# A change to a kernel

A Trainium2 kernel in raw Bass. Each change is traced through the code before it is run; then its result is given, and at the end why.

## The inputs

The reference program's inputs, by name, type and shape:

~~~text
L0_attn_x: float32 [8, 1024, 256]
L0_attn_w_attn: float32 [256, 768]
L0_attn_w_proj: float32 [256, 256]
L0_ffn_router_weight: float32 [64, 256]
L0_ffn_expert_bias: float32 [64]
L0_ffn_w1: float32 [64, 256, 128]
L0_ffn_w2: float32 [64, 128, 256]
L0_ffn_sw1: float32 [512, 256]
L0_ffn_sw2: float32 [256, 512]
L1_attn_W_qkv: float32 [256, 768]
L1_attn_b_qkv: float32 [768]
L1_attn_W_out: float32 [256, 256]
L1_attn_b_out: float32 [256]
L1_ffn_router_w: float32 [256, 8]
L1_ffn_router_bias: float32 []
L1_ffn_gate_w: float32 [8, 256, 128]
L1_ffn_up_w: float32 [8, 256, 128]
L1_ffn_down_w: float32 [8, 128, 256]
L1_ffn_s_gate_w: float32 [256, 512]
L1_ffn_s_up_w: float32 [256, 512]
L1_ffn_s_down_w: float32 [512, 256]
~~~

## The kernel

This version passes the check below. Parts that the changes do not touch are left out, as marked.

~~~python
import concourse.bass as bass
from concourse import mybir
from contextlib import ExitStack
fp32 = mybir.dt.float32
f32r = mybir.dt.float32r
bf16 = mybir.dt.bfloat16
u32 = mybir.dt.uint32
i32 = mybir.dt.int32
ALU = mybir.AluOpType
ACT = mybir.ActivationFunctionType
AX = mybir.AxisListType
B, T, C = 8, 1024, 256
N = B * T
NH, HD = 16, 16
P = 128
KC = C // P
BLK = 512
TPB = BLK // P
NBLK = N // BLK
GH = 4
NG = NH // GH
VW = HD + 1
KB = T // P
E0, K0, F0, SF0 = 64, 6, 128, 512
CAP = 2 * ((512 * K0 + E0 - 1) // E0)
# ... lines 26 to 28 left out
def take(eng, *pairs):
    for sem, n in pairs:
        eng.sem_inc(sem, -n)
class Phase:
    def __init__(self, nc, name):
        self.nc, self.name, self.ctx, self.sems = nc, name, ExitStack(), []
    def sb(self, name, shape, dt=fp32):
        return self.ctx.enter_context(self.nc.sbuf_tensor(f"{self.name}_{name}", shape, dt))
    def ps(self, name, shape, dt=fp32):
        return self.ctx.enter_context(self.nc.psum_tensor(f"{self.name}_{name}", shape, dt))
    def sem(self, name):
        self.sems.append(self.nc.alloc_semaphore(f"{self.name}_{name}"))
        return self.sems[-1]
# ... lines 42 to 47 left out
def phase_qkv(nc, x_d, w_d, qh_d, ql_d, kh_d, kl_d, v_d):
    with Phase(nc, "qkv") as ph:
# ... lines 50 to 65 left out
        tp = ph.ps("tp", [P, KC, BLK])
        qk = ph.ps("qk", [P, 4, BLK])
        vp = ph.ps("vp", [P, 2, 2, C])
# ... lines 69 to 71 left out
        consts = ph.sem("consts")
# ... lines 73 to 95 left out
        with nc.Block() as block:
            @block.sync
            def _(e):
                e.dma_start(wf[:], w_d).then_inc(w_loaded, 16)
                def load(b, j):
                    e.dma_start(x[:, j], x_v[b, j]).then_inc(x_loaded[j], 16)
# ... lines 102 to 113 left out
                for j in range(2):
                    load(0, j)
                with e.Fori(0, B - 1) as b:
                    for j in range(2):
                        e.wait_ge(x_free, 1)
                        load(b + 1, j)
# ... lines 120 to 124 left out
            def _(e):
                e.memset(mhalf[:], -0.5)
                e.memset(vo[:].rearrange("p j t h d -> p (j t h) d")[:, :, HD:VW], 1.0).then_inc(consts, 1)
                e.memset(ident[:], 0.0).then_inc(consts, 1)
                e.wait_ge(consts, 2)
                e.affine_select(out=ident[:], in_=ident[:], compare_op=ALU.not_equal, fill=1.0, base=0,
                                pattern=[[-1, P]], channel_multiplier=1).then_inc(w_split, 1)
                with e.Fori(0, B):
# ... lines 133 to 137 left out
            def _(e):
# ... lines 139 to 144 left out
                with e.Fori(0, B):
# ... lines 146 to 167 left out
            def _(e):
# ... lines 169 to 171 left out
                e.wait_ge(consts, 1)
                with e.Fori(0, B):
                    for j in range(2):
                        e.wait_ge(xt_ready, 1)
                        e.wait_ge(xhl_free, 1)
                        e.activation(xh[:], tp[:], ACT.Copy).then_inc(xh_ready, 1)
                        e.wait_ge(stored[j], STORES)
                        for c in range(4):
                            e.wait_ge(qk_ready, c + 1)
                            e.activation(oh[:, j, c], qk[:, c], ACT.Copy).then_inc(qkh_ready, 1)
                        for m in range(2):
                            e.wait_ge(v_ready, m + 1)
                            e.activation(vo[:, j, 2 * m:2 * m + 2, :, 0:HD],
                                         vp[:, m].rearrange("p t (h d) -> p t h d", d=HD),
                                         ACT.Copy).then_inc(v_out, 1)
# ... lines 187 to 190 left out
            def _(e):
# ... lines 192 to 194 left out
                with e.Fori(0, 2 * B):
                    for t in range(TPB):
                        e.wait_ge(xn_ready, t + 1)
                        for k in range(KC):
                            i = e.transpose(tp[:, k, t * P:(t + 1) * P], xn[:, t, k * P:(k + 1) * P], ident[:])
                    i.then_inc(xt_ready, 1)
                    e.wait_ge(xhl_ready, 1)
                    for c in range(4):
                        e.wait_ge(qk_free, c + 1)
                        terms = [(wa, xa, k) for k in range(KC) for wa, xa in ((wh, xh), (wh, xl), (wl, xh))]
                        for n, (wa, xa, k) in enumerate(terms):
                            i = e.matmul(qk[:, c], wa[:, k, c * P:(c + 1) * P], xa[:, k],
                                         start=n == 0, stop=n == len(terms) - 1)
                        i.then_inc(qk_ready, 1)
                    e.wait_ge(v_free, 1)
                    for t in range(TPB):
                        terms = [(xa, wa, k) for k in range(KC) for xa, wa in ((xh, wh), (xh, wl), (xl, wh))]
                        for n, (xa, wa, k) in enumerate(terms):
                            i = e.matmul(vp[:, t // 2, t % 2], xa[:, k, t * P:(t + 1) * P], wa[:, k, 2 * C:3 * C],
                                         start=n == 0, stop=n == len(terms) - 1)
                        if t == 1:
                            i.then_inc(v_ready, 1)
                        if t == TPB - 1:
                            i.then_inc(xhl_free, 1)
                            e.drain().then_inc(v_ready, 1)
                    take(e, (xn_ready, TPB), (xhl_ready, 1), (qk_free, 4), (v_free, 1))
# ... lines 221 to 243 stand in the diff
        stack_loaded = [ph.sem(f"stack_loaded{j}") for j in range(NBUF)]
        m_scores = ph.sem("m_scores")
        m_free = ph.sem("m_free")
        pieces_done = ph.sem("pieces_done")
        max_ready = ph.sem("max_ready")
        maxt_ready = ph.sem("maxt_ready")
        nmt_ready = ph.sem("nmt_ready")
        mrow_loaded = ph.sem("mrow_loaded")
# ... lines 252 to 281 stand in the diff
        o_rows = o_d.rearrange("(g p) (h t) -> g h p t", p=P, h=2)
        with nc.Block() as block:
            @block.sync
            def _(e):
                def maxima_row(j):
                    return qs[SR:SR + 1, j].bitcast(fp32).rearrange("o h (k p) -> o (h k) p", p=P)
                def load(g, j):
                    for name, dst, parts in (("qh", qs, (0, 1)), ("ql", qs, (2, 3)),
                                             ("kh", ks, (0, 2)), ("kl", ks, (1, 3))):
                        for r in parts:
                            e.dma_start(dst[r * HD:(r + 1) * HD, j].bitcast(fp32), src_rows[name][g]
                                        ).then_inc(stack_loaded[j], 16)
                    e.dma_start(vs[:, j], v_rows[g]).then_inc(stack_loaded[j], 16)
                    e.dma_start(maxima_row(j), zero[:]).then_inc(stack_loaded[j], 16)
                def row(j):
# ... lines 297 to 466 stand in the diff
    def __call__(self, ins):
        ins.then_inc(self.sem, 1)
        self.n += 1
        self.eng.wait_ge(self.sem, self.n)
    def settle(self):
        self(self.eng.drain())
    def close(self):
        take(self.eng, (self.sem, self.n))
        self.n = 0
def identity(e, step, ident):
    step(e.memset(ident[:], 0.0))
    step(e.affine_select(out=ident[:], in_=ident[:], compare_op=ALU.not_equal, fill=1.0, base=0,
                         pattern=[[-1, ident.shape[0]]], channel_multiplier=1))
def split_weights(e, step, wf, wh, wl):
    step(e.tensor_copy(wh[:], wf[:]))
    step(e.tensor_tensor(wl[:], wf[:], wh[:].bitcast(fp32), ALU.subtract))
def parts3(ah, al, bh, bl):
    return ((ah, bh), (ah, bl), (al, bh))
def product(e, out, lhs, rhs, n_k, first=True, last=True, **kw):
    terms = [(a(k), b(k)) for k in range(n_k) for a, b in parts3(lhs[0], lhs[1], rhs[0], rhs[1])]
    for n, (a, b) in enumerate(terms):
        i = e.matmul(out, a, b, start=first and n == 0, stop=last and n == len(terms) - 1, **kw)
    return i
def variance(e, step, src, st, mv, ve, var_ready):
    for t in range(TPB):
        e.bn_stats(st[:, t], src[:, t])
# ... lines 493 to 501 left out
def pipeline(e, stages):
# ... lines 503 to 507 left out
    with e.Fori(2, B) as i:
# ... lines 509 to 512 left out
def phase_project_route(nc, layer, o_d, x_d, wp_d, rw_d, rb_d, yb_d, xo_d, xh_d, xl_d, xg_d, rt_d):
    E, K, NB = (E0, K0, E0) if layer == 0 else (E1, K1, 1)
    with Phase(nc, f"prj{layer}") as ph:
# ... lines 516 to 539 left out
        sb = ph.sb("sb", [P, TPB, E + 8 - K])
# ... lines 541 to 546 left out
        o_ps = ph.ps("o_ps", [P, 2, NG, P])
        t_ps = ph.ps("t_ps", [P, KC, BLK])
        y_ps = ph.ps("y_ps", [P, TPB, C])
        l_ps = ph.ps("l_ps", [P, TPB, E])
        r_ps = ph.ps("r_ps", [E, BLK])
# ... lines 552 to 565 left out
        o_free = ph.sem("o_free")
# ... lines 567 to 586 left out
        scores = ph.sem("scores")
# ... lines 588 to 599 left out
        o_rows = o_d.rearrange("(b g p) (j t) -> b j p g t", b=B, p=P, j=2)
        r_rows = rt_d.rearrange("e (b j t) -> b j e t", b=B, j=2)
        with nc.Block() as block:
            @block.sync
            def _(e):
                def load_o(b, j):
                    e.dma_start(o[:, j], o_rows[b, j]).then_inc(o_loaded[j], 16)
                def load_x(b, j):
                    e.dma_start(x[:, j], tiles(x_d)[b, j]).then_inc(x_loaded[j], 16)
                def stages(a, b, c, d, loads=True):
                    if a is not None:
                        e.wait_ge(o_free, 1)
                        if loads:
                            load_o(a[0] + 1, a[1])
                        take(e, (o_free, 1))
# ... lines 615 to 646 left out
                with e.Fori(2, B - 1) as i:
# ... lines 648 to 655 left out
            def _(e):
                step = Chain(e, pool_chain)
                identity(e, step, ident)
                step(e.memset(mhalf[:], -0.5))
                e.sem_inc(pe_consts, 1)
                step.close()
# ... lines 662 to 672 left out
            def _(e):
                step = Chain(e, dve_chain)
                e.wait_ge(w_loaded, 48 if layer == 0 else 64)
                split_weights(e, step, wf, wh, wl)
                step(e.memset(sb[:, :, E:E + 8 - K], 3e38))
                step(e.memset(pick[:, :, K:8], 3e38))
                e.sem_inc(pe_consts, 1)
                step.close()
# ... lines 681 to 693 left out
                def divide():
                    for t in range(TPB):
                        e.wait_ge(o_turned, t + 1)
                        heads = o_ps[:, t % 2].rearrange("p g (h d) -> p (g h) d", d=32)
                        if layer == 0:
                            step(e.reciprocal(rden[:, t], heads[:, :, HD]))
                        else:
                            step(e.tensor_scalar(den[:], heads[:, :, HD], 1e-6, None, ALU.add))
                            step(e.reciprocal(rden[:, t], den[:]))
                        e.tensor_tensor(att[:, t].rearrange("p (h d) -> p h d", d=HD), heads[:, :, 0:HD],
# ... lines 704 to 706 left out
                def softmax_shift():
                    e.wait_ge(logits, 1)
                    step(e.reduce_max(lmax[:], l_ps[:], AX.X))
# ... lines 710 to 712 left out
                def choose(j):
                    e.wait_ge(scores, 1)
                    if layer == 1:
                        step(e.reduce_sum(ssum[:], sc[:], AX.X))
# ... lines 717 to 724 left out
                    for t in range(TPB):
                        e.match_replace(rep[:, t], pick[:, t], sb[:, t], -3e38)
                    step.settle()
                    choice = e.tensor_scalar(mask[:], rep[:, :, 0:E], -1e38, None, ALU.is_lt)
# ... lines 729 to 734 left out
                    step(e.reduce_sum(ssum[:], sc[:], AX.X))
# ... lines 736 to 740 left out
                    take(e, (scores, 1))
                def stages(a, b, c, d):
# ... lines 743 to 756 left out
                    if a is not None:
                        e.wait_ge(ah_ready, 1)
                        e.tensor_tensor(al[:], t_ps[:], ah[:].bitcast(fp32), ALU.subtract).then_inc(al_ready, 1)
                        take(e, (ah_ready, 1))
                    if c is not None:
                        e.wait_ge(xh_ready, 1)
                        e.tensor_tensor(xl[:, c[1]], t_ps[:], xh[:, c[1]].bitcast(fp32), ALU.subtract
                                        ).then_inc(xl_ready, 1)
                        take(e, (xh_ready, 1))
                    step.close()
                pipeline(e, stages)
            @block.scalar
            def _(e):
# ... lines 770 to 772 left out
                def stages(a, b, c, d):
                    if c is not None:
# ... lines 775 to 777 left out
                        for t in range(TPB):
                            e.activation(xn[:, j, t, 0:C], xo[:, j, t], ACT.Identity, bias=nmr[:, 1, t:t + 1],
                                         scale=rs[:, 1, t:t + 1]).then_inc(xn_ready, 1)
                        take(e, (r_stored[j], R_STORES), (x_scale, 1))
                    if b is not None:
# ... lines 783 to 785 left out
                        for t in range(TPB):
                            i = e.activation(yn[:, t], y[:, t], ACT.Identity, bias=nmr[:, 0, t:t + 1],
                                             scale=rs[:, 0, t:t + 1])
                        i.then_inc(yn_ready, 1)
                        take(e, (x_stored[j], X_STORES), (y_scale, 1))
                    if d is not None:
                        if layer == 0:
                            e.wait_ge(logits, 1)
                            e.activation(sc[:], l_ps[:], ACT.Sigmoid).then_inc(scores, 1)
                            take(e, (logits, 1))
                        else:
                            e.wait_ge(shifted, 1)
                            e.activation(sc[:], ls[:], ACT.Exp).then_inc(scores, 1)
                            take(e, (shifted, 1))
                    if a is not None:
                        e.wait_ge(att_turned, 1)
                        e.activation(ah[:], t_ps[:], ACT.Copy).then_inc(ah_ready, 1)
                        take(e, (att_turned, 1))
                    if c is not None:
                        e.wait_ge(xn_turned, 1)
                        e.activation(xh[:, c[1]], t_ps[:], ACT.Copy).then_inc(xh_ready, 1)
                        take(e, (xn_turned, 1))
                    if d is not None:
                        e.wait_ge(choice_turned, 1)
                        e.activation(rt[:, d[1]], r_ps[:], ACT.Copy).then_inc(rt_ready, 1)
# ... lines 811 to 816 left out
            def _(e):
                e.wait_ge(pe_consts, 2)
                e.sem_inc(y_free, 1)
                def turn(src, ready):
                    for t in range(TPB):
                        e.wait_ge(ready, t + 1)
                        for k in range(KC):
                            i = e.transpose(t_ps[:, k, t * P:(t + 1) * P], src[:, t, k * P:(k + 1) * P], ident[:])
                    return i
                def stages(a, b, c, d):
# ... lines 827 to 852 left out
                    if a is not None:
                        turn(att, att_ready).then_inc(att_turned, 1)
                        e.sem_inc(o_free, 1)
# ... lines 856 to 869 left out
def phase_shared_and_slots(nc, xh_d, xl_d, s1_d, s2_d, mt_d, acc0_d, acc1_d, xg_d, slots):
    HALF = N // 2
    ROUNDS = CAP // 8
    with Phase(nc, "shf") as ph:
# ... lines 874 to 886 left out
        zero = ph.sb("zero", [P, 2048])
# ... lines 888 to 890 left out
        both = ph.sb("both", [E0, 2, CAP])
        first = ph.sb("first", [E0, CAP])
# ... lines 893 to 924 left out
        with nc.Block() as block:
            @block.sync
            def _(e):
                def load(b, j):
                    e.dma_start(xh[:, j].bitcast(fp32), turned(xh_d)[b, j]).then_inc(loaded[j], 16)
                    e.dma_start(xl[:, j].bitcast(fp32), turned(xl_d)[b, j]).then_inc(loaded[j], 16)
# ... lines 931 to 964 left out
            def _(e):
# ... lines 966 to 988 left out
                e.tensor_tensor(first[:], first[:], both[:, 0], ALU.add).then_inc(list_ready, 1)
# ... lines 990 to 992 left out
            def _(e):
# ... lines 994 to 996 left out
                for n in range(N // (P * ZR)):
                    e.dma_start(acc1_v[n], zero[:]).then_inc(zeros_stored, 16)
                for d in (acc0_d, acc1_d):
                    e.dma_start(d[N:N + DUMMY], zero[0:DUMMY, 0:C]).then_inc(zeros_stored, 16)
                e.dma_start(xg_d[N:N + DUMMY], zero[0:DUMMY, 0:XW]).then_inc(zeros_stored, 16)
                for j in range(2):
                    e.sem_inc(stored[j], 16)
                with e.Fori(0, B):
                    for j in range(2):
# ... lines 1006 to 1011 left out
                        e.activation(hh[:], hg[:, j], ACT.Copy).then_inc(hg_ready, 1)
                        e.wait_ge(stored[j], 16)
                        e.wait_ge(y_ready, 1)
                        e.activation(out[:, j], y_ps[:], ACT.Copy).then_inc(out_ready, 1)
# ... lines 1016 to 1022 left out
            def _(e):
# ... lines 1024 to 1044 left out
                e.transpose(i_ps[:], first[:], ident[0:E0, 0:E0]).then_inc(list_turned, 1)
def phase_experts(nc, slots, xg_d, w1_d, w2_d, acc0_d, acc1_d):
    with Phase(nc, "exp") as ph:
        NBUF = 2
# ... lines 1049 to 1056 left out
        t_ps = ph.ps("t_ps", [P, NBUF, BLK])
# ... lines 1058 to 1161 left out
def phase_linear_qkv(nc, x1_d, acc0_d, acc1_d, w_d, bqk_d, bv_d, x2_d, fq_d, fqh_d, fql_d, fkh_d, fkl_d, fkt_d, v_d):
    FE = 1e-4
    with Phase(nc, "lqk") as ph:
# ... lines 1165 to 1190 left out
        t_ps = ph.ps("t_ps", [P, 2, BLK])
# ... lines 1192 to 1230 left out
        with nc.Block() as block:
            @block.sync
            def _(e):
                def load(b, j):
                    e.dma_start(a0[:, j], tiles(acc0_d[0:N])[b, j]).then_inc(loaded[j], 16)
                    e.dma_start(a1[:, j], tiles(acc1_d[0:N])[b, j]).then_inc(loaded[j], 16)
                    e.dma_start(x1[:, j], tiles(x1_d)[b, j]).then_inc(loaded[j], 16)
# ... lines 1238 to 1290 left out
            def _(e):
# ... lines 1292 to 1301 left out
                with e.Fori(0, B):
                    for j in range(2):
# ... lines 1304 to 1309 left out
                        e.tensor_tensor(xl[:], t_ps[:], xh[:].bitcast(fp32), ALU.subtract).then_inc(xl_ready, 1)
# ... lines 1311 to 1324 left out
            def _(e):
                e.wait_ge(bias_ready, 1)
                e.sem_inc(stored, STORES)
                with e.Fori(0, B):
                    for j in range(2):
                        e.wait_ge(y_scale, 1)
                        for t in range(TPB):
                            i = e.activation(a1[:, j, t], a0[:, j, t], ACT.Identity, bias=nmr[:, t:t + 1],
                                             scale=rs[:, t:t + 1])
                        i.then_inc(yn_ready, 1)
                        e.wait_ge(x_scale, 1)
                        for t in range(TPB):
                            e.activation(xn[:, t], x1[:, j, t], ACT.Identity, bias=nmr[:, t:t + 1],
                                         scale=rs[:, t:t + 1]).then_inc(xn_ready, 1)
                        e.wait_ge(xn_turned, 1)
                        e.activation(xh[:], t_ps[:], ACT.Copy).then_inc(xh_ready, 1)
                        e.wait_ge(stored, STORES)
                        e.sem_inc(loads_due, 1)
                        for c in range(4):
# ... lines 1344 to 1346 left out
                            e.activation(ex[:, c % 2], qk[:, c], ACT.Exp, bias=bqk[:, c:c + 1]).then_inc(exp_ready, 1)
                            if c:
                                e.wait_ge(drained, c)
                                e.activation(oh[:, c - 1], phi[:, c - 1], ACT.Copy).then_inc(oh_ready, 1)
                        e.wait_ge(drained, 4)
                        e.activation(oh[:, 3], phi[:, 3], ACT.Copy).then_inc(oh_ready, 1)
# ... lines 1353 to 1383 left out
def phase_linear_attention(nc, fq_d, fqh_d, fql_d, fkh_d, fkl_d, fkt_d, v_d, o_d):
    G, F = 2 * B, 8
    NBUF = 2
    with Phase(nc, "lin") as ph:
# ... lines 1388 to 1396 left out
        ot = ph.sb("ot", [P, 2, BLK])
        a_ps = ph.ps("a_ps", [P, 2, F // 2, P])
        b_ps = ph.ps("b_ps", [P, 2, F // 2, P])
        o_ps = ph.ps("o_ps", [P, 2, BLK])
# ... lines 1401 to 1411 left out
        ot_ready = ph.sem("ot_ready")
        o_free = ph.sem("o_free")
        ot_stored = ph.sem("ot_stored")
        LOADS = 16 * (2 * F + 5)
        scores = (a_ps, b_ps)
# ... lines 1417 to 1420 left out
        o_rows = o_d.rearrange("(g s p) (h t) -> g h p s t", s=2, p=P, h=2)
        with nc.Block() as block:
            @block.sync
            def _(e):
                def load(g, j):
                    for dst, name in ((qx[0], "fqh"), (qx[1], "fql")):
                        for h in range(F):
                            e.dma_start(dst[h * HD:(h + 1) * HD, j, h].bitcast(fp32),
                                        rows[name][g, h * HD:(h + 1) * HD]).then_inc(loaded[j], 16)
                    e.dma_start(kk[0][:, j].bitcast(fp32), rows["fkh"][g]).then_inc(loaded[j], 16)
                    e.dma_start(kk[1][:, j].bitcast(fp32), rows["fkl"][g]).then_inc(loaded[j], 16)
                    e.dma_start(fq[:, j], rows["fq"][g]).then_inc(loaded[j], 16)
                    e.dma_start(kt[:, j], kt_rows[g]).then_inc(loaded[j], 16)
                    e.dma_start(vs[:, j], v_rows[g]).then_inc(loaded[j], 16)
                def outputs(g):
                    for h in range(2):
                        e.wait_ge(ot_ready, h + 1)
                        e.sem_inc(o_free, 1)
                        e.dma_start(o_rows[g, h], ot[:]).then_inc(ot_stored, 16)
                    take(e, (ot_ready, 2))
# ... lines 1441 to 1450 left out
            def _(e):
                step = Chain(e, pool_chain)
                step(e.memset(tri[:], 1.0))
                step(e.affine_select(out=tri[:], in_=tri[:], compare_op=ALU.is_ge, fill=0.0, base=0,
                                     pattern=[[1, P]], channel_multiplier=-1))
                step(e.memset(own[:], 1.0))
                step(e.affine_select(out=own[:], in_=own[:], compare_op=ALU.is_ge, fill=0.0, base=0,
                                     pattern=[[-HD, F]], channel_multiplier=1))
                step(e.affine_select(out=own[:], in_=own[:], compare_op=ALU.is_ge, fill=0.0, base=HD - 1,
                                     pattern=[[HD, F]], channel_multiplier=-1))
# ... lines 1461 to 1465 left out
            def _(e):
# ... lines 1467 to 1472 left out
                with e.Fori(0, G):
                    step(e.memset(state[:], 0.0))
                    e.sem_inc(state_ready, 1)
                    for c in range(KB):
                        e.wait_ge(a_ready, c + 1)
                        src = scores[c % 2][:].rearrange("p a h q -> p (a h) q")
# ... lines 1479 to 1484 left out
                    e.wait_ge(s_ready, KB)
# ... lines 1486 to 1488 left out
            def _(e):
                e.sem_inc(ot_stored, 16)
                with e.Fori(0, 2 * G):
                    e.wait_ge(o_ready, 1)
                    e.wait_ge(ot_stored, 16)
                    e.activation(ot[:], o_ps[:], ACT.Copy).then_inc(ot_ready, 1)
                    take(e, (o_ready, 1), (ot_stored, 16))
                e.wait_ge(ot_stored, 16)
            @block.tensor
            def _(e):
                def chunk_scores(j, c):
                    cols = slice(c * P, (c + 1) * P)
                    for s in range(2):
                        heads = slice(4 * s, 4 * s + 4)
# ... lines 1503 to 1506 left out
                def chunk_outputs(j, c):
                    cols = slice(c * P, (c + 1) * P)
                    oc = slice((c % TPB) * P, (c % TPB + 1) * P)
                    if c % TPB == 0:
                        e.wait_ge(o_free, 1)
# ... lines 1512 to 1526 left out
                e.sem_inc(o_free, 1)
                with e.Fori(0, G // NBUF):
                    for j in range(NBUF):
                        e.wait_ge(loaded[j], LOADS)
# ... lines 1531 to 1536 left out
def phase_gated_ffn(nc, xh_d, xl_d, x3_d, wt_d, weights, out_d):
    NCH = E1 + SF1 // P
    gw_d, sgw_d, uw_d, suw_d, dw_d, sdw_d = weights
    with Phase(nc, "ffn") as ph:
# ... lines 1541 to 1589 left out
        with nc.Block() as block:
            @block.sync
            def _(e):
                def load(b, j):
                    e.dma_start(xh[:, j].bitcast(fp32), turned(xh_d)[b, j]).then_inc(x_loaded[j], 16)
                    e.dma_start(xl[:, j].bitcast(fp32), turned(xl_d)[b, j]).then_inc(x_loaded[j], 16)
                    e.dma_start(wt[:, j], wt_rows[b, j].unsqueeze(0).broadcast_to((P, E1, BLK))
                                ).then_inc(w_loaded[j], 16)
                    e.dma_start(x3[:, j], tiles(x3_d)[b, j]).then_inc(w_loaded[j], 16)
# ... lines 1599 to 1672 left out
            def _(e):
                for n in range(3):
                    e.wait_ge(raw_loaded[n], 32)
                    e.activation(wh[n][:], raw[n][:], ACT.Copy).then_inc(high_ready, 1)
                for j in range(2):
                    e.sem_inc(stored[j], 16)
                def normalise(j):
                    e.wait_ge(stored[j], 16)
                    e.wait_ge(scale_ready, 1)
                    for t in range(TPB):
                        i = e.activation(yn[:, j, t], y_ps[:, j, t], ACT.Identity, bias=nmr[:, t:t + 1],
                                         scale=rs[:, t:t + 1])
                    i.then_inc(yn_ready, 1)
                    take(e, (stored[j], 16), (scale_ready, 1))
                def hidden(j, prev):
                    for c in range(NCH):
# ... lines 1689 to 1691 left out
                        e.activation(hh[:, c % 3], hid[:, c % 2], ACT.Copy).then_inc(hh_ready, 1)
# ... lines 1693 to 1704 left out
            def _(e):
# ... lines 1706 to 1711 left out
                def down_product(j, c, wait):
                    e.wait_ge(hl_ready, wait)
                    for t in range(TPB):
                        cols = slice(t * P, (t + 1) * P)
                        i = product(e, y_ps[:, j, t], (lambda _: hh[:, c % 3, cols], lambda _: hl[:, c % 3, cols]),
                                    (lambda _: down(wh[2])[:, c], lambda _: down(wl[2])[:, c]), 1,
                                    first=c == 0 and t % 2 == 0, last=c == NCH - 1, skip_group_check=True)
# ... lines 1719 to 1745 left out
    heads = (B * NG * P, T)
# ... lines 1747 to 1814 left out
~~~

## The check

Each version is built for the chip and then run in the instruction-level simulator with its race detector on. The run must end, and the outputs must be finite and agree with the reference within bounds. A version can fail by a data race, a semaphore race, a deadlock, NaN or inf, wrong values, a read of memory that it has not written, or a refusal by the build. The simulator fills memory that was never written with NaN and refuses most reads of bytes that still belong to an earlier tile. The race detector takes semaphore waits and drains, with what follows from them, as order. Queue order serves between TensorE's matmuls and transposes, except in the row-tile case below; on another engine it does not order a compute instruction's write after an earlier compute instruction's read, whatever the distance. It also counts as data races, when nothing orders them, two engines on one PSUM bank and 32-partition quadrant, reads included; two matmuls from different row tiles of one tiling mode into one bank and quadrant; and two Pool instructions in which different Q7 cores both read or both write the same 16 partitions, the cores being counted from each operand's start partition. A wait on an engine's compute instruction covers its earlier compute instructions. Most reads of SBUF or PSUM bytes last written under another tensor's name are refused, padding included.

## Change 1, to the kernel above

~~~diff
--- before.py
+++ after.py
@@ -221,23 +221,25 @@
 def phase_softmax_attention(nc, qh_d, ql_d, kh_d, kl_d, v_d, o_d):
     G = B * NG
     NBUF = 3
+    NPR = 4
+    MBUF = 3
     SR = 4 * HD
     with Phase(nc, "att") as ph:
         qs = ph.sb("qs", [P, NBUF, GH, T], f32r)
         ks = ph.sb("ks", [P, NBUF, GH, T], f32r)
         vs = ph.sb("vs", [P, NBUF, KB, GH * VW])
-        pr = ph.sb("pr", [P, 2, GH, BLK])
+        pr = ph.sb("pr", [P, NPR, GH, BLK])
         ot = ph.sb("ot", [P, 2, BLK])
         zero = ph.sb("zero", [32, P])
         identf = ph.sb("identf", [P, P])
         identb = ph.sb("identb", [P, P], bf16)
         causal = ph.sb("causal", [P, P], bf16)
         mx = ph.sb("mx", [P, 2, GH, KB])
+        mxs = ph.sb("mxs", [P, GH, KB])
         nmt = ph.sb("nmt", [32, P], f32r)
         e_ps = ph.ps("e_ps", [P, 2, 2, BLK])
-        m_ps = ph.ps("m_ps", [P, 2, BLK])
+        m_ps = ph.ps("m_ps", [P, MBUF, BLK])
         o_ps = ph.ps("o_ps", [P, BLK])
-        t_ps = ph.ps("t_ps", [32, P])
         consts = ph.sem("consts")
         consts_pe = ph.sem("consts_pe")
         const_chain = ph.sem("const_chain")
@@ -252,30 +254,50 @@
         e_scores = ph.sem("e_scores")
         exp_done = ph.sem("exp_done")
         mask_due = ph.sem("mask_due")
-        exp_relayed = ph.sem("exp_relayed")
         masked = ph.sem("masked")
         pv_done = ph.sem("pv_done")
         ot_ready = ph.sem("ot_ready")
         o_free = ph.sem("o_free")
         ot_stored = [ph.sem(f"ot_stored{j}") for j in range(2)]
         LOADS = 16 * 10
-        LOOPS = G // NBUF
+        LOOPS = (G - 4) // NBUF
         steps = [(h, k, p) for h in range(2) for k in range(4 * h + 4) for p in range(2)]
-        pieces = [(q, h, n) for q in range(KB) for h in range(q // 4 + 1) for n in range(GH)]
-        MSTEPS = 20
+        pieces = []
+        for q in range(KB):
+            for h in range(q // 4 + 1):
+                per = max(1, min(GH, BLK // (min(BLK, (q + 1) * P - h * BLK))))
+                if (q, h) == (1, 0):
+                    pieces += [(q, h, (0, 1)), (q, h, (2,)), (q, h, (3,))]
+                else:
+                    pieces += [(q, h, tuple(range(n, n + per))) for n in range(0, GH, per)]
+        NPC, MEND, MAXIMA = len(pieces), 19, 20
+        assert NPC % MBUF == 0
         def width(h, k):
             return BLK - max(0, k * P - h * BLK)
+        def keys(q, h):
+            return min(BLK, (q + 1) * P - h * BLK)
         def diagonal(s):
             h, k, p = steps[s]
             return k * P >= h * BLK
-        def share(s):
-            n = len(pieces)
-            return range(n * min(s, MSTEPS) // MSTEPS, n * min(s + 1, MSTEPS) // MSTEPS)
-        def nth(s):
-            return sum(diagonal(r) == diagonal(s) for r in range(s + 1))
+        def shares():
+            order = list(range(MEND, len(steps))) + list(range(MEND))
+            load = [keys(q, h) * len(heads) + 96 for q, h, heads in pieces]
+            work = [width(*steps[s][:2]) + 160 for s in order]
+            out, n, done, due = {}, 0, 0.0, 0.0
+            for s, w in zip(order, work):
+                due += w * sum(load) / sum(work)
+                out[s] = []
+                while n < NPC and done + load[n] / 2 <= due:
+                    done += load[n]
+                    out[s].append(n)
+                    n += 1
+            return out
+        share = shares()
         NDIAG = sum(diagonal(s) for s in range(len(steps)))
-        NFULL = len(steps) - NDIAG
         UNITS = len(steps) // 2
+        LAG = 2
+        def masks_before(u):
+            return sum(diagonal(2 * (v % UNITS)) for v in range(-LAG, u + 1)) * 2
         src_rows = {n: d.rearrange("(g h d) t -> g d h t", h=GH, d=HD)
                     for n, d in (("qh", qh_d), ("ql", ql_d), ("kh", kh_d), ("kl", kl_d))}
         v_rows = v_d.rearrange("(g k p) c -> g p k c", k=KB, p=P)
@@ -297,170 +319,204 @@
                     e.wait_ge(nmt_ready, 1)
                     e.dma_start(maxima_row(j), nmt[:].bitcast(fp32)).then_inc(mrow_loaded, 16)
                     take(e, (nmt_ready, 1))
-                def outputs(g, j, more):
-                    for h in range(2):
-                        e.wait_ge(ot_ready, h + 1)
-                        e.sem_inc(o_free, 1)
-                        e.dma_start(o_rows[g, h], ot[:, h]).then_inc(ot_stored[h], 16)
-                        if h == 0 and more:
-                            row((j + 1) % NBUF)
-                    take(e, (ot_ready, 2))
-                e.wait_ge(consts, 1)
+                def outputs(g, h):
+                    e.wait_ge(ot_ready, 1)
+                    e.sem_inc(o_free, 1)
+                    e.dma_start(o_rows[g, h], ot[:, h]).then_inc(ot_stored[h], 16)
+                    take(e, (ot_ready, 1))
+                def group(g, nxt, loads, more):
+                    outputs(g - 1, 1)
+                    if loads:
+                        load(g + 2, (nxt + 1) % NBUF)
+                    outputs(g, 0)
+                    if more:
+                        row(nxt)
                 for j in range(NBUF):
+                    e.wait_ge(consts, j + 1)
                     load(j, j)
                 row(0)
-                with e.Fori(0, LOOPS - 1) as i:
+                outputs(0, 0)
+                row(1)
+                with e.Fori(0, LOOPS) as i:
                     for j in range(NBUF):
-                        outputs(NBUF * i + j, j, True)
-                        load(NBUF * i + j + NBUF, j)
-                for g in range(NBUF * (LOOPS - 1), G):
-                    outputs(g, g % NBUF, g < G - 1)
-                    if g + NBUF < G:
-                        load(g + NBUF, g % NBUF)
+                        group(NBUF * i + j + 1, (j + 2) % NBUF, True, True)
+                for g in range(NBUF * LOOPS + 1, G):
+                    group(g, (g + 1) % NBUF, g + 2 < G, g + 1 < G)
+                outputs(G - 1, 1)
             @block.gpsimd
             def _(e):
-                e.memset(zero[:], 0.0).then_inc(const_chain, 1)
-                e.memset(identf[:], 0.0).then_inc(const_chain, 1)
-                e.memset(causal[:], 0.0).then_inc(const_chain, 1)
-                e.wait_ge(const_chain, 3)
-                e.affine_select(out=causal[:], in_=causal[:], compare_op=ALU.is_ge, fill=-1e30, base=0,
-                                pattern=[[-1, P]], channel_multiplier=1).then_inc(consts_pe, 1)
-                e.affine_select(out=identf[:], in_=identf[:], compare_op=ALU.not_equal, fill=1.0, base=0,
-                                pattern=[[-1, P]], channel_multiplier=1).then_inc(const_chain, 1)
-                e.wait_ge(const_chain, 4)
-                e.tensor_copy(identb[:], identf[:]).then_inc(const_chain, 1)
-                e.wait_ge(const_chain, 5)
+                step = Chain(e, const_chain)
+                step(e.memset(zero[:], 0.0))
+                step(e.memset(qs[SR:P, 0].bitcast(fp32), 0.0))
+                e.sem_inc(consts, 1)
+                step(e.memset(causal[:], 0.0))
+                step(e.affine_select(out=causal[:], in_=causal[:], compare_op=ALU.is_ge, fill=-1e30, base=0,
+                                     pattern=[[-1, P]], channel_multiplier=1))
+                identity(e, step, identf)
+                step(e.tensor_copy(identb[:], identf[:]))
                 e.sem_inc(consts_pe, 1)
-                e.memset(qs[SR:P].bitcast(fp32), 0.0).then_inc(consts, 1)
+                for j in range(1, NBUF):
+                    step(e.memset(qs[SR:P, j].bitcast(fp32), 0.0))
+                    e.sem_inc(consts, 1)
+                step.close()
                 with e.Fori(0, G):
                     for s, (h, k, p) in enumerate(steps):
                         if diagonal(s):
-                            e.wait_ge(mask_due, nth(s))
-                            e.sem_inc(exp_relayed, 1)
-                            blk = pr[:, k % 2, 2 * p:2 * p + 2, 0:P]
+                            e.wait_ge(mask_due, sum(diagonal(r) for r in range(s + 1)))
+                            blk = pr[:, (s // 2) % NPR, 2 * p:2 * p + 2, 0:P]
                             e.affine_select(out=blk, in_=blk, compare_op=ALU.is_ge, fill=0.0, base=0,
                                             pattern=[[0, 2], [1, P]], channel_multiplier=-1).then_inc(masked, 1)
                     take(e, (mask_due, NDIAG))
             @block.vector
             def _(e):
-                e.memset(o_ps[:], 0.0).then_inc(consts_pe, 1)
-                e.memset(ks[SR:P].bitcast(fp32), 0.0).then_inc(pieces_done, 1)
-                e.wait_ge(pieces_done, 1)
-                take(e, (pieces_done, 1))
-                e.memset(ks[SR:SR + 1].bitcast(fp32), 1.0).then_inc(consts_pe, 1)
+                for j in range(NBUF):
+                    e.memset(ks[SR:P, j].bitcast(fp32), 0.0).then_inc(pieces_done, 1)
+                    e.wait_ge(pieces_done, 1)
+                    take(e, (pieces_done, 1))
+                    e.memset(ks[SR:SR + 1, j].bitcast(fp32), 1.0).then_inc(consts_pe, 1)
+                    if j == 0:
+                        e.memset(o_ps[:], 0.0).then_inc(consts_pe, 1)
+                        e.memset(mx[:], -3e38).then_inc(pieces_done, 1)
+                        e.wait_ge(pieces_done, 1)
+                        take(e, (pieces_done, 1))
                 with e.Fori(0, G):
-                    for n, (q, h, hd) in enumerate(pieces):
-                        w = min(BLK, (q + 1) * P - h * BLK)
+                    for n, (q, h, heads) in enumerate(pieces):
+                        w = keys(q, h)
                         e.wait_ge(m_scores, n + 1)
-                        i = e.reduce_max(mx[:, h, hd, q:q + 1], m_ps[:, n % 2, 0:w], AX.X)
-                        i.then_inc(m_free, 1)
+                        src = m_ps[:, n % MBUF, 0:len(heads) * w].rearrange("p (n w) -> p n w", w=w)
+                        e.reduce_max(mx[:, h, heads[0]:heads[-1] + 1, q], src, AX.X).then_inc(m_free, 1)
                     e.drain().then_inc(pieces_done, 1)
                     e.wait_ge(pieces_done, 1)
-                    e.tensor_tensor(mx[:, 0, :, 4:8], mx[:, 0, :, 4:8], mx[:, 1, :, 4:8], ALU.max
-                                    ).then_inc(max_ready, 1)
-                    take(e, (m_scores, len(pieces)), (pieces_done, 1))
+                    e.tensor_tensor(mxs[:], mx[:, 0], mx[:, 1], ALU.max).then_inc(pieces_done, 1)
+                    e.wait_ge(pieces_done, 2)
+                    e.sem_inc(max_ready, 1)
+                    take(e, (m_scores, NPC), (pieces_done, 2))
             @block.scalar
             def _(e):
                 def maxima():
                     e.wait_ge(maxt_ready, 1)
-                    e.activation(nmt[:], t_ps[:], ACT.Copy, scale=-1.0).then_inc(nmt_ready, 1)
+                    e.activation(nmt[:], e_ps[0:32, 0, 1, BLK - P:BLK], ACT.Copy, scale=-1.0).then_inc(nmt_ready, 1)
                     take(e, (maxt_ready, 1))
-                def outputs(h):
-                    e.wait_ge(pv_done, 4 + 8 * h)
+                def outputs(h, products_done):
+                    e.wait_ge(pv_done, products_done)
                     e.wait_ge(ot_stored[h], 16)
                     e.activation(ot[:, h], o_ps[:], ACT.Copy).then_inc(ot_ready, 1)
                     take(e, (ot_stored[h], 16))
-                def group(more):
+                def group(first, more):
                     for s, (h, k, p) in enumerate(steps):
                         w, u = width(h, k), s // 2
-                        if p == 0 and u >= 2:
-                            e.wait_ge(pv_done, u - 1)
+                        if p == 0:
+                            e.wait_ge(pv_done, u + 1)
                         e.wait_ge(e_scores, s + 1)
-                        i = e.activation(pr[:, k % 2, 2 * p:2 * p + 2, 0:w], e_ps[:, s % 2, :, 0:w], ACT.Exp)
-                        i.then_inc(mask_due if diagonal(s) else exp_done, 1)
-                        if u == 4 and p == 1:
-                            outputs(0)
-                        if s == MSTEPS + 2 and more:
+                        e.activation(pr[:, u % NPR, 2 * p:2 * p + 2, 0:w], e_ps[:, s % 2, :, 0:w], ACT.Exp
+                                     ).then_inc(exp_done, 1)
+                        if s == 2 * LAG - 1 and not first:
+                            outputs(1, NPR)
+                        if s == 2 * (LAG + 3) + 1:
+                            outputs(0, NPR + 4)
+                        if s == MAXIMA and more:
                             maxima()
-                    outputs(1)
                     take(e, (pv_done, UNITS), (e_scores, len(steps)))
                 for h in range(2):
                     e.sem_inc(ot_stored[h], 16)
+                e.sem_inc(pv_done, NPR)
                 maxima()
-                with e.Fori(0, G - 1):
-                    group(True)
-                group(False)
+                group(True, True)
+                with e.Fori(0, G - 2):
+                    group(False, True)
+                group(False, False)
+                outputs(1, NPR)
                 for h in range(2):
                     e.wait_ge(ot_stored[h], 16)
             @block.tensor
             def _(e):
                 def piece(j, n):
-                    q, h, hd = pieces[n]
-                    w = min(BLK, (q + 1) * P - h * BLK)
-                    diag = h == q // 4
-                    if n >= 2:
-                        e.wait_ge(m_free, n - 1)
-                    i = e.matmul(m_ps[:, n % 2, 0:w], qs[:, j, hd, q * P:(q + 1) * P],
-                                 ks[:, j, hd, h * BLK:h * BLK + w], start=True, stop=not diag)
-                    if diag:
-                        i = e.matmul(m_ps[:, n % 2, w - P:w], identb[:], causal[:], start=False, stop=True)
-                    i.then_inc(m_scores, 1)
+                    q, h, heads = pieces[n]
+                    w = keys(q, h)
+                    e.wait_ge(m_free, n + 1)
+                    for i, hd in enumerate(heads):
+                        out = m_ps[:, n % MBUF, i * w:(i + 1) * w]
+                        ins = e.matmul(out, qs[:, j, hd, q * P:(q + 1) * P], ks[:, j, hd, h * BLK:h * BLK + w],
+                                       start=True, stop=h != q // 4)
+                        if h == q // 4:
+                            ins = e.matmul(out[:, w - P:w], identb[:], causal[:], start=False, stop=True)
+                    ins.then_inc(m_scores, 1)
+                    if n == NPC - 1:
+                        take(e, (m_free, NPC))
                 def maxima():
                     e.wait_ge(max_ready, 1)
-                    e.transpose(t_ps[:], mx[:, 0].rearrange("p h k -> p (h k)"), identf[:]).then_inc(maxt_ready, 1)
-                    take(e, (max_ready, 1), (m_free, len(pieces)))
-                def scores(j, s):
+                    e.transpose(e_ps[0:32, 0, 1, BLK - P:BLK], mxs[:].rearrange("p h k -> p (h k)"), identf[:]
+                                ).then_inc(maxt_ready, 1)
+                    take(e, (max_ready, 1))
+                def exponentials(s, first):
+                    e.wait_ge(exp_done, s + 1)
+                    if diagonal(s - 2) and not (first and s < 2):
+                        e.sem_inc(mask_due, 1)
+                def scores(j, s, first):
                     h, k, p = steps[s]
                     w = width(h, k)
-                    if s >= 2:
-                        e.wait_ge(exp_relayed if diagonal(s - 2) else exp_done, nth(s - 2))
+                    exponentials(s, first)
                     for n in range(2):
                         hd = 2 * p + n
                         i = e.matmul(e_ps[:, s % 2, n, 0:w], ks[:, j, hd, k * P:(k + 1) * P],
                                      qs[:, j, hd, (h + 1) * BLK - w:(h + 1) * BLK], start=True, stop=True)
                     i.then_inc(e_scores, 1)
                 def products(j, u):
-                    h, k, _ = steps[2 * u]
+                    if u < 0:
+                        j = (j - 1) % NBUF
+                    h, k, _ = steps[2 * (u % UNITS)]
                     w = width(h, k)
-                    s = 2 * u + 1
-                    e.wait_ge(masked if diagonal(s) else exp_done, nth(s))
+                    if diagonal(2 * (u % UNITS)):
+                        e.wait_ge(masked, masks_before(u))
                     if k == 0:
                         e.wait_ge(o_free, 1)
                         take(e, (o_free, 1))
                     for hd in range(GH):
                         i = e.matmul(o_ps[32 * hd:32 * hd + VW, BLK - w:BLK], vs[:, j, k, hd * VW:(hd + 1) * VW],
-                                     pr[:, k % 2, hd, 0:w], start=k == 0, stop=k == 4 * h + 3)
+                                     pr[:, u % NPR, hd, 0:w], start=k == 0, stop=k == 4 * h + 3)
                     i.then_inc(pv_done, 1)
-                def group(j, more):
+                def group(j, first, more, more2):
                     e.wait_ge(mrow_loaded, 16)
                     take(e, (mrow_loaded, 16))
-                    nxt = (j + 1) % NBUF
-                    if more:
-                        e.wait_ge(stack_loaded[nxt], LOADS)
-                        take(e, (stack_loaded[nxt], LOADS))
+                    nxt, nxt2 = (j + 1) % NBUF, (j + 2) % NBUF
                     for s in range(len(steps)):
-                        scores(j, s)
-                        if more:
-                            for n in share(s):
-                                piece(nxt, n)
-                            if s == MSTEPS + 1:
-                                maxima()
-                        if s % 2 and s > 1:
-                            products(j, s // 2 - 1)
-                    products(j, UNITS - 1)
-                    take(e, (exp_relayed, NDIAG), (masked, NDIAG), (exp_done, NFULL))
+                        scores(j, s, first)
+                        if s == MAXIMA and more:
+                            maxima()
+                        if s == MEND and more2:
+                            e.wait_ge(stack_loaded[nxt2], LOADS)
+                            take(e, (stack_loaded[nxt2], LOADS))
+                        if more2 if s >= MEND else more:
+                            for n in share[s]:
+                                piece(nxt2 if s >= MEND else nxt, n)
+                        if s % 2 and not (first and s < 2 * LAG):
+                            products(j, s // 2 - LAG)
+                    take(e, (exp_done, len(steps)), (masked, NDIAG))
                 e.sem_inc(o_free, 1)
-                e.wait_ge(consts_pe, 4)
+                e.sem_inc(m_free, MBUF)
+                e.sem_inc(exp_done, 2)
+                e.sem_inc(masked, masks_before(-1))
+                e.wait_ge(consts_pe, 5)
                 e.wait_ge(stack_loaded[0], LOADS)
                 take(e, (stack_loaded[0], LOADS))
-                for n in range(len(pieces)):
+                for n in range(NPC):
                     piece(0, n)
                 maxima()
+                e.wait_ge(stack_loaded[1], LOADS)
+                take(e, (stack_loaded[1], LOADS))
+                for s in range(MEND, len(steps)):
+                    for n in share[s]:
+                        piece(1, n)
+                group(0, True, True, True)
                 with e.Fori(0, LOOPS):
                     for j in range(NBUF):
-                        group(j, True)
-                for g in range(NBUF * LOOPS, G):
-                    group(g % NBUF, g < G - 1)
+                        group((j + 1) % NBUF, False, True, True)
+                for g in range(NBUF * LOOPS + 1, G):
+                    group(g % NBUF, False, g + 1 < G, g + 2 < G)
+                for s in range(2):
+                    exponentials(s, False)
+                for u in range(-LAG, 0):
+                    products(G % NBUF, u)
 class Chain:
     def __init__(self, eng, sem):
         self.eng, self.sem, self.n = eng, sem, 0
~~~

### Trace

1. Diff, in order.
 - Buffers: `pr` goes from 2 to 4 slots and `mxs` is new. `m_ps` grows from 2 to 3 banks and `t_ps` is gone.
 - Semaphores and tables: `exp_relayed` is dropped. `pieces` now groups heads, and `shares`, `masks_before`, `MEND`=19, `MAXIMA`=20 and `LAG`=2 are new.
 - Sync: `outputs(g, h)` handles one half, and `group` reorders loads and rows.
 - Pool: constants go through `Chain`, with `consts` incremented per buffer and `mask_due` now fed by PE.
 - Vector: per-buffer memsets, `mx` preset to -3e38, grouped `reduce_max`, then `mxs`.
 - Scalar: credit scheme on `pv_done`, and `nmt` is read from `e_ps[0:32, 0, 1, BLK - P:BLK]`.
 - PE: credits on `m_free`, `exp_done` and `masked`; products lag by two units; the transpose lands in `e_ps`.

2. Space. PSUM holds `e_ps` 4 banks, `m_ps` 3 and `o_ps` 1, which is 8 of 8. SBUF is about 48+48+6.4+32+4 KiB plus small tiles, near 141 KiB, well under the limit.

3. Pieces. q=0 gives 1 piece; q=1 gives 3 by the special case; q=2 and q=3 give 4 each; q=4 gives 4+1; q=5 gives 4+2; q=6 and q=7 give 8 each. The sum is 39, and 39 % 3 = 0, so the assert holds and slots line up across groups. Does a second head's `start=True` in one bank damage the first head? It clears bits, not data, as the Trainium skill's PSUM page states, and the first head's causal add has already been issued before it. This closes.

4. `m_free`. PE adds 3, and piece n waits for n+1, meaning the reduce of piece n-3 is done. At n=38 the take of 39 follows a wait for 39, so the value never goes negative and 3 credits return. `m_scores` may pass 39 when pieces of the next set start at s=19, but increments come from PE in order and the vector's take of 39 leaves the surplus. This closes.

5. `mx` and `mxs`. Halves h=1 with q<4 are never reduced into; `e.memset(mx[:], -3e38)` with its wait writes them first. `mxs` is overwritten only after all 39 later pieces, whose matmuls follow the earlier transpose on PE, so `wait_ge(m_scores, 39)` covers that read.

6. Constants. `consts_pe` receives 1 from Pool and 3+1 from the vector, which is 5, matching `wait_ge(consts_pe, 5)`. `consts` reaches j+1 before `load(j, j)`, so the memset of `qs[SR:P, j]` precedes the DMA of the zero row.

7. Units. There are 24 steps, 12 units and 16 diagonal steps. `pv_done` starts at 4 and unit u waits for u+1, so product u-4 has freed the `pr` slot; 12 % 4 = 0. `exp_done` starts at 2, so step s waits for the exponential of s-2. `masks_before(-1)` is 4 and `masks_before(9)` is 4+8+4=16, equal to the take of NDIAG. In group 1 at u=-2 the value is 4+14-16=2, as waited for. The epilogue runs `exponentials` for s=0,1 and two products on (2-1)=1=31 % 3. These close.

8. Output and loads. `outputs(1, NPR)` at s=3 waits for the earlier group's last product, issued at s=3 on PE; `outputs(0, NPR+4)` at s=11 waits for product 3, issued at s=11. Product 4 waits on `o_free`. Sync for group 1 loads group 3 into buffer 0 after `outputs(0, 1)`; LOOPS=9 covers groups 1 to 27, and the tail loads 30 and 31. No cycle appears.

9. Transpose target. Bank (0, 1) of `e_ps` also belongs to the even score steps. What orders the transpose against the exponential of step 20? In `group`, `scores(j, s)` runs first at s=20 (h=1, k=6, p=0, width 512-256=256). It writes `e_ps[:, 0, n, 0:256]` for n=0,1 and its last matmul increments `e_scores` to 21. Scalar may then run `e.activation(pr[...], e_ps[:, s % 2, :, 0:w], ACT.Exp ...)`, which reads columns 0:256 of both banks on all partitions.

10. Meanwhile PE goes on to `maxima()`: its only wait is `e.wait_ge(max_ready, 1)`, raised by the vector, and then it writes `e_ps[0:32, 0, 1, 384:512]`. The columns differ from 0:256, but the bank and the first quadrant are the same. The wait in `exponentials(20)` covers only the exponential of step 18. The vector's chain to `max_ready` contains no wait on scalar work for step 20; it hangs on `m_scores`, issued by PE earlier. So the ScalarE read and the TensorE write of one bank and quadrant are unordered. The Trainium skill's PSUM page says such a pair collides even at disjoint columns.

11. The other side. Scalar at s=20 does the exponential, whose `then_inc(exp_done, 1)` precedes `maxima()`, then reads columns 384:512 into `nmt`. PE at s=22 waits `exp_done` >= 23, that is, with 2 credits, 21 exponentials: step 20 only. `scores(22)` then writes columns 0:128 of the same bank. Products at s=21 (u=8) wait on masks of steps up to 17, and the pieces at s=20 and 21 wait on `m_free`, so neither covers the `nmt` read. The first wait on it is `mrow_loaded` in the next group. This pair is unordered too.

12. The prologue's own transpose is safe: `scores(0)` comes after `mrow_loaded`, which follows the `nmt` copy.

13. Weighing. Counts, buffers and loads close. The transposed maxima in `e_ps` share a bank with a live score slot, with no semaphore between PE and ScalarE on either side. The first case comes in group 0 at step 20, before any output is complete, and lacks order on every schedule. The forecast is a failure by a data race of the PSUM bank kind.

Verdict before the run: it fails with a data race (chance of passing: 5 in 100).

### Result

The version failed with a data race.

~~~text
PsumBankConflict: PSUM bank conflict (core 0): Activation READ(att_e_ps) and the earlier PE WRITE(att_e_ps) both use PSUM bank 1, partitions 0-31, and nothing orders them: the earlier instruction is PE instruction #1144 and engine Activation is only synchronized with PE instructions through #1143.
Prior Instruction I-1518 :  PE Matmult wait:S[att_max_ready]>=1 out=[dt.float32@att_e_ps_set+896:[[2048, 32], [1, 128]]] in=[dt.float32@att_identf_set:[[128, 128], [1, 128]], dt.float32@att_mxs_set:[[32, 128], [1, 32]]] start_tensor_calc=True stop_tensor_calc=True is_transpose=True tile_size=(128, 32) tile_position=(0, 0)  update:S[att_maxt_ready]++1
Current Instruction I-962 : ACT Activation wait:S[att_e_scores]>=21 out=[dt.float32@att_pr_set+4096:[[8192, 128], [512, 2], [1, 256]]] in=[dt.float32@att_e_ps_set:[[2048, 128], [512, 2], [1, 256]], 0, 1, 0] func=ActivationFunctionType.Exp  update:S[att_exp_done]++1
~~~

## Trying a fix

Steps 9 to 11 already found this fault. PE instruction #1144 is the `maxima()` transpose into `e_ps`, and the Activation waiting `att_e_scores` >= 21 is step 20's exponential, ordered only through #1143. A repair must order both sides: exponential before transpose, and the `nmt` copy before `scores(22)`.

~~~diff
--- before.py
+++ after.py
@@ -450,5 +450,5 @@
                     take(e, (max_ready, 1))
                 def exponentials(s, first):
-                    e.wait_ge(exp_done, s + 1)
+                    e.wait_ge(exp_done, s + 2 if s == MAXIMA + 2 else s + 1)
                     if diagonal(s - 2) and not (first and s < 2):
                         e.sem_inc(mask_due, 1)
@@ -482,5 +482,6 @@
                     for s in range(len(steps)):
                         scores(j, s, first)
-                        if s == MAXIMA and more:
+                        if s == MAXIMA + 1 and more:
+                            e.wait_ge(exp_done, MAXIMA + 3)
                             maxima()
                         if s == MEND and more2:
~~~

With two credits, `exp_done` >= 23 puts the transpose after exponential 20. At step 22 the wait for 24 covers exponential 21, which ScalarE issues after the `nmt` copy. `scores(21)` is issued before either wait and uses the other two banks, so no cycle forms. Totals and takes are unchanged. The remaining risk is another fault that this early race hid, since no later group has yet been checked. Chance of passing: 86 in 100.

The patched version passed the check.

The check found no fault in the patched version, which was not run on a chip. The patch cures the fault. The try's "must order both sides: exponential before transpose" is too strong: a transpose ahead of the `scores(20)` matmuls would also serve, if the `nmt` copy were then ordered before those matmuls too. Given up: `scores(22)` no longer overlaps exponential 21, even in the last group, which has no maxima.

## Why change 1 failed

The rule that decides is the check's: accesses of two engines to one PSUM bank and quadrant, reads included, need an order that follows from semaphore waits or drains, and disjoint columns do not help. Before the change `t_ps` was a tensor apart from `e_ps`, so no exponential read its bank.

A chip would meet the fault where the accesses overlap in time: the Trainium skill's PSUM page gives `PSUM_COLLISION` and mostly wrong data for colliding reads. Not run there.

The trace in hindsight. Steps 9 and 10 decided it.

Step 5 is partly false: "all 39 later pieces, whose matmuls follow the earlier transpose". `share[19]` holds pieces 0 and 1 (due about 924; 304 and 912 fit, 1392 does not), issued at step 19 before the transpose at step 20. Its closing still holds, because piece 38 follows the transpose.

Step 11 is false in "The first wait on it is `mrow_loaded`": `exponentials(23)` waits for 24, two of them credits, hence for exponential 21, which ScalarE issues after the `nmt` copy. Its race between that copy and `scores(22)` stands by the code, though the message does not show it; the patched version lacks it, because there the wait for 24 comes before `scores(22)`.

Step 13 says too much in "before any output is complete": product 4, issued at step 13, waits on `o_free`, so by step 20 the first half of group 0 is already copied to `ot`, and its store may be done.

The pass supports the closings of steps 2 to 8 in the simulator.

To carry over. When a result moves from its own PSUM bank into unused columns of a live one, check both the write and the later read against every other engine's access to that bank and quadrant, and whether the semaphore already awaited is raised before or after the new instruction.
